# A change to a kernel

A Trainium2 kernel in raw Bass. Each change is traced through the code before it is run; then its result is given, and at the end why.

## The inputs

The reference program's inputs, by name, type and shape:

~~~text
L0_attn_x: float32 [2, 1024, 256]
L0_attn_Wq: float32 [256, 256]
L0_attn_Wk: float32 [256, 256]
L0_attn_Wv: float32 [256, 256]
L0_attn_Wp: float32 [256, 256]
L0_attn_bp: float32 [256]
L0_ffn_W_fc: float32 [1024, 256]
L0_ffn_W_proj: float32 [256, 1024]
L1_attn_wq_a: float32 [192, 256]
L1_attn_q_a_ln_w: float32 [192]
L1_attn_wq_b: float32 [3072, 192]
L1_attn_wkv_a: float32 [128, 256]
L1_attn_kv_a_ln_w: float32 [64]
L1_attn_wkv_b: float32 [4096, 64]
L1_attn_wo: float32 [256, 2048]
L1_ffn_w1: float32 [704, 256]
L1_ffn_w2: float32 [704, 256]
L1_ffn_w3: float32 [256, 704]
~~~

## The kernel

This version passes the check below. Parts that the changes do not touch are left out, as marked.

~~~python
import concourse.bass as bass
from concourse import mybir
from contextlib import ExitStack
F32 = mybir.dt.float32
F32R = mybir.dt.float32r
BF16 = mybir.dt.bfloat16
ALU = mybir.AluOpType
ACT = mybir.ActivationFunctionType
AX = mybir.AxisListType
P = 128
B, T, E = 2, 1024, 256
NT = T // P
KE = E // P
HALF = 512
# ... lines 15 to 22 left out
TOK_B = TOK_G // 2
# ... lines 24 to 29 left out
QL, KL = 192, 64
# ... lines 31 to 43 left out
class Phase:
# ... lines 45 to 48 left out
    def sem(self, name):
        s = self.ctx.enter_context(self.nc.semaphore(f"{self.tag}_{name}"))
        self.sems.append(s)
        return s
    def part(self, tag):
# ... lines 54 to 108 left out
def act_high(e, banks, units, turned, high):
    for u, (srcs, hi, _) in enumerate(units):
        e.wait_ge(turned, u + 1)
        m, n = srcs[0].shape[-1], srcs[0].shape[0] * len(srcs)
        e.activation(hi, banks[u % len(banks)][0:m, 0:n], ACT.Copy).then_inc(high, 1)
def dve_low(e, banks, units, high, low):
    for u, (srcs, hi, lo) in enumerate(units):
# ... lines 116 to 119 left out
        e.tensor_tensor(lo, banks[u % len(banks)][0:m, 0:n], hi[0:m].bitcast(F32), ALU.subtract).then_inc(low, 1)
# ... lines 121 to 155 left out
def weights0(nc, C, W, Wq, Wk, Wv, Wp, Wfc, Wproj):
    with Phase(nc, "w0") as ph:
# ... lines 158 to 198 left out
        with nc.Block() as block:
# ... lines 200 to 214 left out
            def _(e):
                link = chained(e, step)
                def ternary(src, dst, came, made):
# ... lines 218 to 226 left out
                    link(e.tensor_tensor(pos[:, :, :], pos[:, :, :], neg[:, :, :], ALU.subtract))
# ... lines 228 to 237 left out
def layer_norm_engines(ph, C, x, came, xn, xt_h, xt_l, banks):
# ... lines 239 to 247 left out
    def dve(e, link):
# ... lines 249 to 259 left out
        for tt in range(NT):
            e.tensor_scalar(xn[:, tt, :], x[:, tt, :], mv[:, tt, 0:1], rstd[:, tt:tt + 1],
                            ALU.subtract, ALU.mult).then_inc(S["xn_ready"], 1)
# ... lines 263 to 270 left out
def project0(ph, C, W, b, x_in, xt_h, xt_l, x, qk_d, v_d, bias, bp):
# ... lines 272 to 286 left out
    def sync(e):
# ... lines 288 to 291 left out
        for mt in range(4):
# ... lines 293 to 295 left out
            for part, stage in ((0, stage_h), (1, stage_l)):
                e.dma_start(qk_d[part, mt * P:(mt + 1) * P, bass.ds(b * T, T)], stage[:, mt, :].bitcast(F32)).then_inc(stored, 16)
# ... lines 298 to 310 left out
    def project_tensor(e, n):
# ... lines 312 to 317 left out
        if kind == "qk":
            m, t = slice(mt * P, (mt + 1) * P), slice(c * HALF, (c + 1) * HALF)
            ins = accumulate(e, bank[:, :], three_products(
                [(W.qk_h[:, k, m], W.qk_l[:, k, m], xt_h[:, k, t], xt_l[:, k, t]) for k in range(KE)]))
        else:
            for i in range(2):
                t = slice((2 * c + i) * P, (2 * c + i + 1) * P)
# ... lines 325 to 327 left out
    def project_scalar(e, n):
        kind, mt, c = jobs[n]
        e.wait_ge(product, n + 1)
        if kind == "qk":
            e.activation(stage_h[:, mt, c * HALF:(c + 1) * HALF], banks[n % 2][:, :], ACT.Copy,
                         scale=factor(mt)).then_inc(high, 1)
        else:
            e.activation(stage_v[:, c, :], banks[n % 2][:, :], ACT.Copy).then_inc(high, 1)
    def project_vector(e, n):
        kind, mt, c = jobs[n]
        if kind == "qk":
            e.wait_ge(high, n + 1)
            at = slice(c * HALF, (c + 1) * HALF)
            e.scalar_tensor_tensor(out=stage_l[:, mt, at], in0=banks[n % 2][:, :], scalar=factor(mt),
                                   in1=stage_h[:, mt, at].bitcast(F32), op0=ALU.mult,
                                   op1=ALU.subtract).then_inc(low, 1)
# ... lines 344 to 349 left out
def feed0(ph, C, W, before, b, xt_h, xt_l, x, bias, acc_d):
# ... lines 351 to 359 left out
        ph.sem(n) for n in ("up", "relu", "squared", "high", "low", "fourth", "joined"))
    down, sums, root, step, biased, added, out = (
        ph.sem(n) for n in ("down", "sums", "root", "step", "biased", "added", "out"))
# ... lines 363 to 366 left out
    def tensor(e):
        def lift(n):
# ... lines 369 to 371 left out
            t = slice(c * HALF, (c + 1) * HALF)
# ... lines 373 to 375 left out
        def drop(c):
# ... lines 377 to 379 left out
            for i in range(4):
                tt = 4 * c + i
                q = slice(i * P, (i + 1) * P)
# ... lines 383 to 398 left out
    def scalar(e):
        def round_h(n):
            c, m = jobs[n]
            e.wait_ge(squared, n + 1)
            e.activation(h_h[:, c, m, :], h[:, n % RING, :], ACT.Copy).then_inc(high, 1)
# ... lines 404 to 427 left out
    def vector(e):
        for tt in range(NT):
            e.tensor_tensor(x[:, tt, :], x[:, tt, :], bias[:, :], ALU.add).then_inc(biased, 1)
        def join(n):
            c, m = jobs[n]
            e.wait_ge(high, n + 1)
            e.tensor_tensor(h_l[:, c, m, :], h[:, n % RING, :], h_h[:, c, m, :].bitcast(F32),
                            ALU.subtract).then_inc(low, 1)
# ... lines 436 to 457 left out
    def sync(e):
        acc = acc_d[b].rearrange("(t p) m -> p t m", p=P)
        for n in range(NT // 2):
            t = slice(2 * n, 2 * n + 2)
# ... lines 462 to 496 left out
class Soft:
    def __init__(self, ph, core):
# ... lines 499 to 502 left out
        self.part = ph.sb("part", [P, NST])
# ... lines 504 to 517 left out
def softmax_dve(e, C, s, n, t, later):
# ... lines 519 to 521 left out
    if t < core.SI:
        c, hd, i = core.steps[t % core.SG]
# ... lines 524 to 527 left out
        if k0:
            so_far = s.part[:, k:k + 1]
# ... lines 530 to 539 left out
def evacuate(e, C, s, n, t, later, parity):
# ... lines 541 to 544 left out
    c, hd, i = core.steps[tt % core.SG]
# ... lines 546 to 548 left out
    for w in range(core.n_units(i)):
# ... lines 550 to 558 left out
        if parity:
            e.activation(dst, src, ACT.Copy).then_inc(mine, 1)
# ... lines 561 to 567 left out
        c, hd, i = core.steps[t % core.SG]
# ... lines 569 to 579 left out
    c, hd, i = core.steps[t % core.SG]
# ... lines 581 to 589 left out
        c, hd, i = core.steps[t % core.SG]
# ... lines 591 to 638 left out
def softmax_out(e, C, s, n, t, later, place):
    core = s.core
    tt = t - core.out_lag
    if (tt >= 0 or later) and tt < core.SI and (tt + 1) % core.per_chunk == 0:
# ... lines 643 to 645 left out
        e.activation(place(n, g, c), C.out[(g * NQC + c) % len(C.out)][:, 0:QC], ACT.Copy).then_inc(s.o_out, 1)
# ... lines 647 to 680 left out
        which = extra(at, g, t)
# ... lines 682 to 686 left out
    which = maxima_of(M_TURN, g, t)
# ... lines 688 to 699 left out
def attend0(nc, C, qk_d, v_d, ot_d, m_d):
    with Phase(nc, "a0") as ph:
        RM = 48
        raw = [ph.sb(f"raw_{n}", [P, H0, TOK_B]) for n in "qk"]
# ... lines 704 to 706 left out
        part = ph.sb("part", [P, G0, 4])
# ... lines 708 to 743 left out
        def rows(hd):
            return slice(64 * (hd // 2), 64 * (hd // 2) + 64)
        with nc.Block() as block:
            @block.sync
            def _(e):
                def load(g):
                    wait(e, ordered, 2 * g)
                    for m, parts in ((0, (0, 1, 0)), (1, (0, 0, 1))):
                        for blk in range(2):
                            for rep, part_ in enumerate(parts):
# ... lines 754 to 756 left out
                                e.dma_start(raw[m][r0:r0 + D0, :, :], src[:, :, at:at + TOK_B]).then_inc(landed[m], 16)
# ... lines 758 to 795 left out
            def _(e):
                def reorder(g):
                    wait(e, b_scored, (g - 2) * SLOTS)
                    for m in range(2):
                        e.wait_ge(landed[m], (g + 1) * 96)
                        src = raw[m][:, :, :].rearrange("p j t -> p t j")
# ... lines 802 to 815 left out
                e.memset(raw[0][:, :, :], 0.0).then_inc(cleared, 1)
# ... lines 817 to 833 left out
            def _(e):
                def free_a(*user):
                    r = AT_A[user] - len(a_banks)
                    if r >= 0:
# ... lines 838 to 840 left out
                        elif kind == "turn":
# ... lines 842 to 928 left out
            def _(e):
                def minimum(g, k):
# ... lines 931 to 934 left out
                    if i >= 4 and w == 0:
                        e.tensor_reduce(part[:, hd, i - 4:i - 3], bank[:, 0:n], AX.X, ALU.min).then_inc(a_maxed, 1)
                        return
                    so_far = -MASKED
                    if w:
                        e.wait_ge(a_maxed, g * SLOTS + k - 1)
                        so_far = part[:, hd, i - 4:i - 3]
# ... lines 942 to 944 left out
                def cut(g, c):
# ... lines 946 to 950 left out
                    e.tensor_tensor(m_hl[:, :, 1, :, :], src, m_hl[:, :, 0, :, :].bitcast(F32), ALU.subtract).then_inc(m_cut, 1)
# ... lines 952 to 959 left out
                e.memset(raw[1][:, :, :], -1.0).then_inc(cleared, 1)
# ... lines 961 to 976 left out
            def _(e):
# ... lines 978 to 985 left out
                def maxima_out(g, c):
                    e.wait_ge(m_turned, 2 * g + c + 1)
                    wait(e, m_saved, 16 * (2 * g + c))
                    e.activation(mt[:, :], bank_b("turn", g, c)[0:32, 0:P], ACT.Copy).then_inc(m_out, 1)
                def output(g, c):
                    e.wait_ge(pv, g * KEYS_B + (4, KEYS_B)[c])
                    wait(e, normed, 2 * g + 2 * c - 1)
                    e.activation(oraw[:, c, :], pv_bank[:, :], ACT.Copy).then_inc(o_out, 1)
# ... lines 994 to 1006 left out
def output0(ph, C, w_p, b, ot_d, acc_d, before):
# ... lines 1008 to 1016 left out
    def load(e):
        heads = ot_d[b * NG:(b + 1) * NG].rearrange("g p t -> p g t")
        for n in range(NT // 2):
            t = slice(2 * n * P, (2 * n + 2) * P)
# ... lines 1021 to 1029 left out
        for sem, value in before:
# ... lines 1031 to 1044 left out
def weights1(ph, C, W, wq_a, wkv_a, w1, w2, w3):
# ... lines 1046 to 1049 left out
    part = ph.sb("part", [P, 3])
# ... lines 1051 to 1084 left out
    def tensor(e):
        for m in range(3):
            e.wait_ge(parts, m + 1)
            e.matmul(C.banks[7][:, m:m + 1], C.ones[:, :], part[:, m:m + 1], start=True, stop=True).then_inc(totals, 1)
    def vector(e):
        link = chained(e, step)
        flat = [m[:, :, :].rearrange("p a c -> p (a c)") for m in mats]
        for m in range(3):
            e.wait_ge(came[m], 32 if m < 2 else 16)
            e.tensor_reduce(part[:, m:m + 1], flat[m], AX.X, ALU.add, apply_absolute_value=True).then_inc(parts, 1)
# ... lines 1095 to 1097 left out
        for m in range(3):
            link(e.tensor_scalar(neg[:, :], flat[m], -1.0, limit[:, m:m + 1], ALU.mult, ALU.is_gt))
            link(e.tensor_scalar(flat[m], flat[m], limit[:, m:m + 1], None, ALU.is_gt))
            link(e.tensor_tensor(flat[m], flat[m], neg[:, :], ALU.subtract))
# ... lines 1102 to 1118 left out
def fuse1(ph, C, W, before, q_ln, wq_b, wkv_b, wo, wf_d):
# ... lines 1120 to 1135 left out
    half = QL - P
    sizes = (P, half)
    turn_banks = C.banks[4:8]
    def load(e):
        e.dma_start(ln[:, 0:1], q_ln[0:P].rearrange("(p a) -> p a", a=1)).then_inc(came, 16)
        e.dma_start(ln[0:half, 1:2], q_ln[P:QL].rearrange("(p a) -> p a", a=1)).then_inc(came, 16)
        heads = wq_b.rearrange("(h r) l -> r h l", r=QHEAD)
        e.dma_start(nope[:, :, :], heads[0:NOPE, :, :]).then_inc(came, 16)
        for n, (hd, odd) in enumerate(((1, 0), (1, 1), (0, 0), (0, 1))):
# ... lines 1145 to 1150 left out
    def sync(e):
        for g in range(NG1):
# ... lines 1153 to 1155 left out
            for part in range(2):
                e.dma_start(wf_d[g][half * part:half * (part + 1), 2, :], wf[0:half, g % 2, 1, part, :]).then_inc(stored[g % 2], 16)
# ... lines 1158 to 1160 left out
        for sem, value in before.psum_free:
# ... lines 1162 to 1182 left out
    def vector(e):
        e.wait_ge(came, 16 * 9)
        for g in range(NG1):
# ... lines 1186 to 1191 left out
            for k, m in enumerate(sizes):
                e.wait_ge(high, 2 * g + k + 1)
                e.tensor_tensor(wf[0:m, g % 2, k, 1, :], f[0:m, g % 2, k, :], wf[0:m, g % 2, k, 0, :].bitcast(F32),
                                ALU.subtract).then_inc(low, 1)
    def scalar(e):
        for g in range(NG1):
            if g >= 2:
                e.wait_ge(stored[g % 2], 48 * (g // 2))
            for k, m in enumerate(sizes):
                e.wait_ge(scaled, 2 * g + k + 1)
                e.activation(wf[0:m, g % 2, k, 0, :], f[0:m, g % 2, k, :], ACT.Copy).then_inc(high, 1)
        act_high(e, turn_banks, units, turned, moved)
        for g in range(NG1):
            e.wait_ge(outp, g + 1)
            e.activation(W.wof[:, g, :], C.banks[2 + g % 2][:, 0:E], ACT.Copy).then_inc(kept, 1)
    return Programs(sync=load), Programs(sync=sync, tensor=tensor, vector=vector, scalar=scalar)
def project1(ph, C, W, b, acc_d, cos, sin, kv_ln, x, xt_h, xt_l, ql_h, ql_l, keys, v):
# ... lines 1209 to 1223 left out
    half = QL - P
    vs = ph.sb("vs", [P, NT, KL])
    units = [([qn[:, tt, k * P:(k + 1) * P] for tt in range(4 * c, 4 * c + 4)],
              ql_h[:, k, c * HALF:(c + 1) * HALF], ql_l[0:m, k, c * HALF:(c + 1) * HALF])
             for k, m in ((0, P), (1, half)) for c in range(NCH)]
# ... lines 1229 to 1238 left out
    def tensor(e):
        pe_ln(e)
        e.wait_ge(xt_ready, n_xt)
        for tt in range(NT):
            if tt >= 4:
                e.wait_ge(lat_out, tt - 3)
            t = slice(tt * P, (tt + 1) * P)
            accumulate(e, banks[tt % 4][:, 0:LAT], three_products(
                [(xt_h[:, k, t], xt_l[:, k, t], W.lat_h[:, k, :], W.lat_l[:, k, :]) for k in range(KE)])).then_inc(product, 1)
    def scalar(e):
        act_ln(e)
        for tt in range(NT):
            e.wait_ge(product, tt + 1)
            e.activation(lat[:, tt, :], banks[tt % 4][:, 0:LAT], ACT.Copy).then_inc(lat_out, 1)
# ... lines 1253 to 1265 left out
    def gpsimd(e):
        link = chained(e, pool_step)
        link(e.memset(ql_l[half:P, 1, :].bitcast(F32), 0.0))
# ... lines 1269 to 1274 left out
        for k, at in ((kk[0], KL), (kk[1], 0)):
            link(e.tensor_tensor(k[:, :, at:at + R], rot[:, 0, :, :], rot[:, 1, :, :], ALU.subtract))
# ... lines 1277 to 1294 left out
        for sem, value in before.psum_free:
# ... lines 1296 to 1302 left out
def feed1(ph, C, W, before, b, xt_h, xt_l, x, acc_d):
# ... lines 1304 to 1308 left out
        ph.sem(n) for n in ("up", "gated", "hidden", "high", "low", "down", "added", "out"))
# ... lines 1310 to 1312 left out
    def tensor(e):
        for sem, value in before.psum_free:
            e.wait_ge(sem, value)
        def lift(n):
            c, m = jobs[n]
            if n >= 2:
                e.wait_ge(hidden, n - 1)
            t = slice(c * HALF, (c + 1) * HALF)
            for j in range(2):
                w = [W.w12[:, k, (j * HT1 + m) * P:(j * HT1 + m + 1) * P] for k in range(KE)]
                ins = accumulate(e, up_banks[n % 2][j][:, :],
                                 [(w[k], xt[:, k, t]) for k in range(KE) for xt in (xt_h, xt_l)])
            ins.then_inc(up, 1)
        def drop(c):
            e.wait_ge(high, (c + 1) * HT1)
            e.wait_ge(low, (c + 1) * HT1)
            for i in range(4):
                tt = 4 * c + i
                q = slice(i * P, (i + 1) * P)
                accumulate(e, down_bank[tt][:, (tt % 2) * E:(tt % 2 + 1) * E],
                           [(hh[:, m, q], W.w3[:, m, :]) for m in range(HT1) for hh in (h_h, h_l)]).then_inc(down, 1)
        for n in range(len(jobs)):
            lift(n)
            if n >= HT1 and n % HT1 == 1:
                drop(n // HT1 - 1)
        drop(NCH - 1)
    def scalar(e):
        def round_h(n):
            c, m = jobs[n]
            e.wait_ge(hidden, n + 1)
            if c:
                e.wait_ge(down, 4)
            e.activation(h_h[:, m, :], h[:, n % RING, :], ACT.Copy).then_inc(high, 1)
        for n in range(len(jobs)):
            e.wait_ge(up, n + 1)
            if n >= RING:
                e.wait_ge(hidden, n - RING + 1)
            e.activation(gate[:, n % RING, :], up_banks[n % 2][0][:, :], ACT.Sigmoid).then_inc(gated, 1)
            if n >= 1:
                round_h(n - 1)
        round_h(len(jobs) - 1)
    def vector(e):
        def rest_h(n):
            c, m = jobs[n]
            e.wait_ge(high, n + 1)
            if c:
                e.wait_ge(down, 4)
            e.tensor_tensor(h_l[:, m, :], h[:, n % RING, :], h_h[:, m, :].bitcast(F32), ALU.subtract).then_inc(low, 1)
        for n in range(len(jobs)):
            e.wait_ge(gated, n + 1)
            if n >= RING:
                e.wait_ge(high, n - RING + 1)
                e.wait_ge(low, n - RING + 1)
            e.tensor_tensor(h[:, n % RING, :], up_banks[n % 2][1][:, :], gate[:, n % RING, :], ALU.mult).then_inc(hidden, 1)
            if n >= 1:
                rest_h(n - 1)
        rest_h(len(jobs) - 1)
        for tt in range(NT):
            e.wait_ge(down, tt + 1 if tt % 2 else tt + 2)
            e.tensor_tensor(x[:, tt, :], down_bank[tt][:, (tt % 2) * E:(tt % 2 + 1) * E], x[:, tt, :],
                            ALU.add).then_inc(added, 1)
    def sync(e):
        acc = acc_d[b].rearrange("(t p) m -> p t m", p=P)
        for n in range(NT // 2):
            t = slice(2 * n, 2 * n + 2)
            e.wait_ge(added, 2 * n + 2)
            e.dma_start(acc[:, t, :], x[:, t, :]).then_inc(out, 16)
        e.wait_ge(out, 16 * (NT // 2))
    made = Programs(tensor=tensor, scalar=scalar, vector=vector, sync=sync)
    made.psum_free = [(added, NT)]
    return made
PREP = 16
def attend1(nc, C, b, wf_d, rows_cos, rows_sin, ql_h, ql_l, keys, v, ot_d):
    core = Core(G1, NG1)
    assert core.SG == PREP
    with Phase(nc, "a1") as ph:
        s = Soft(ph, core)
        q = [[[ph.sb(f"q{u}{hd}{part}", [P, T], F32R) for part in "hl"] for hd in range(2)] for u in range(2)]
        wf = [ph.sb(f"wf{u}", [P, 3, 2 * P], F32R) for u in range(2)]
        raw, swap = ph.sb("raw", [P, T]), ph.sb("swap", [P, T])
        ct, st = ph.sb("ct", [P, T]), ph.sb("st", [P, T])
        ot = ph.sb("ot", [P, 2, T])
        tables = ph.sem("tables")
# ... lines 1396 to 1402 stand in the diff
        PE_ROWS = (slice(64, 128), slice(0, 64))
        LAT_ROWS = (slice(0, 64), slice(64, 128))
        def place(g, k):
            return C.banks[k % 4] if isinstance(g, int) and g == 0 else C.prep
        def prep_pe(e, g, u, k, later):
# ... lines 1408 to 1421 stand in the diff
            accumulate(e, place(g, k)[:, :], [
                (wf[u][:, a, m], x[:, kt, t])
                for a, kt, x in ((0, 0, ql_h), (0, 0, ql_l), (1, 0, ql_h), (2, 1, ql_h), (2, 1, ql_l))]).then_inc(lifted, 1)
        def wf_count(g, u):
            return (g - u) * 8 + 16
        def prep_act(e, g, u, k, later):
# ... lines 1428 to 1435 stand in the diff
                e.wait_ge(lifted, g * 4 + k + 1)
                t = slice((k - 2) * HALF, (k - 1) * HALF)
                for hd in range(2):
# ... lines 1439 to 1477 stand in the diff
            g = t // PREP
            return n * 2 + g + 1, (g + 1) % 2, at[t % PREP]
        with nc.Block() as block:
            @block.sync
            def _(e):
                def load(g, u, later):
                    if later:
# ... lines 1485 to 1494 stand in the diff
                load(0, 0, 0)
                e.dma_start(ct[:, :], rows_cos).then_inc(tables, 16)
                e.dma_start(st[:, :], rows_sin).then_inc(tables, 16)
                exchange(0)
                load(1, 1, 0)
                exchange(1)
                for n in range(1, NG1 // 2):
                    load(n * 2, 0, 1)
                    exchange(n * 2)
                    load(n * 2 + 1, 1, 1)
                    store(n * 2 - 2, 0)
                    exchange(n * 2 + 1)
                    store(n * 2 - 1, 1)
                for u in range(2):
                    store(NG1 - 2 + u, u)
                for u in range(2):
                    e.wait_ge(ot_out[u], 16 * (NG1 // 2))
            @block.tensor
            def _(e):
                def score(g, hd, i, k0, k1):
                    qh, ql = q[g][hd]
                    kh, kl = keys[hd]
                    a = slice(i * P, (i + 1) * P)
                    return [(qh[:, a], kh[:, k0:k1]), (ql[:, a], kh[:, k0:k1]), (qh[:, a], kl[:, k0:k1])]
                def value(g, hd, k):
                    return v[:, k, :]
# ... lines 1521 to 1528 stand in the diff
                        prep_pe(e, *nxt, True)
                for k in range(4):
                    prep_pe(e, 0, 0, k, False)
                core.iterate(e, slot, core.out_lag + 1)
            @block.vector
            def _(e):
                def slot(n, t, later, last):
                    softmax_dve(e, C, s, n, t, later)
                    nxt = next_pair(n, t, last, AT_DVE)
                    if nxt:
                        prep_dve(e, *nxt)
                for k in (2, 3):
                    prep_dve(e, 0, 0, k)
                e.wait_ge(tables, 32)
                for k in range(6):
                    rotate(e, 0, k)
                for k in (4, 5):
                    prep_dve(e, 0, 0, k)
                core.iterate(e, slot, core.out_lag + 1)
            @block.scalar
            def _(e):
                def place(n, g, c):
                    return ot[:, g % 2, c * QC:(c + 1) * QC]
                def slot(n, t, later, last):
                    wait_place(e, core, n, t, later, ot_out)
                    softmax_out(e, C, s, n, t, later, place)
                    softmax_act(e, C, s, n, t, later)
                    nxt = next_pair(n, t, last, AT_ACT)
                    if nxt:
                        prep_act(e, *nxt, True)
                for k in range(6):
                    prep_act(e, 0, 0, k, False)
                core.iterate(e, slot, core.out_lag + 1)
            @block.gpsimd
            def _(e):
                def slot(n, t, later, last):
                    if t < core.SI:
                        softmax_pool(e, s, n, t)
                    nxt = next_pair(n, t, last, AT_POOL)
                    if nxt:
                        g, _, k = nxt
                        rotate(e, g, k)
                e.wait_ge(tables, 32)
                core.iterate(e, slot, 0)
def output1(nc, C, W, b, ot_d, acc_d, out_d):
    with Phase(nc, "o1") as ph:
        x = ph.sb("x", [P, NT, E])
        ot = ph.sb("ot", [P, NG1, T])
        came = [ph.sem(f"came{i}") for i in range(NT)]
        product, added, out = (ph.sem(n) for n in ("product", "added", "out"))
        with nc.Block() as block:
            @block.sync
            def _(e):
                def pair(a, n):
                    return a[:, 2 * n:2 * n + 2, :]
                acc = acc_d[b].rearrange("(t p) m -> p t m", p=P)
                heads = ot_d[bass.ds(b * NG1, NG1)].rearrange("g p t -> p g t")
                for tt in range(NT):
                    t = slice(tt * P, (tt + 1) * P)
                    e.dma_start(ot[:, :, t], heads[:, :, t]).then_inc(came[tt], 16)
                    if tt % 2 == 0:
                        e.dma_start(pair(x, tt // 2), pair(acc, tt // 2)).then_inc(came[tt], 16)
                for n in range(NT // 2):
                    e.wait_ge(added, 2 * n + 2)
                    e.dma_start(pair(out_d[b].rearrange("(t p) m -> p t m", p=P), n), pair(x, n)).then_inc(out, 16)
                e.wait_ge(out, 16 * (NT // 2))
            @block.tensor
            def _(e):
                for tt in range(NT):
                    e.wait_ge(came[tt], 16 if tt % 2 else 32)
                    accumulate(e, C.banks[tt][:, 0:E],
                               [(ot[:, g, tt * P:(tt + 1) * P], W.wof[:, g, :]) for g in range(NG1)]).then_inc(product, 1)
            @block.vector
            def _(e):
                for tt in range(NT):
                    if tt % 2 == 0:
                        e.wait_ge(came[tt], 32)
                    e.wait_ge(product, tt + 1)
                    e.tensor_tensor(x[:, tt, :], C.banks[tt][:, 0:E], x[:, tt, :], ALU.add).then_inc(added, 1)
class Named:
    pass
def program(nc, x, Wq, Wk, Wv, Wp, bp, Wfc, Wproj, wq_a, q_ln, wq_b, wkv_a, kv_ln, wkv_b, wo, w1, w2, w3,
# ... lines 1611 to 1619 left out
    with ExitStack() as ctx:
# ... lines 1621 to 1633 left out
        with ExitStack() as layer:
# ... lines 1635 to 1638 left out
            with ExitStack() as dense:
# ... lines 1640 to 1649 left out
                with nc.Fori(0, B) as b:
                    with Phase(nc, "d0") as ph:
                        p = project0(ph.part("p0"), C, W, b, x_in, xt_h, xt_l, xb, qk_d, v_d, bias, bp)
                        run(nc, p, feed0(ph.part("f0"), C, W, p, b, xt_h, xt_l, xb, bias, acc_d))
# ... lines 1654 to 1659 left out
            with Phase(nc, "ww") as ph:
                w = weights1(ph.part("w1"), C, W, wq_a, wkv_a, w1, w2, w3)
                outputs = [output0(ph.part(f"o0b{b}"), C, w_p, b, ot_d, acc_d, w.psum_free) for b in range(B)]
                turn = w.turn([free for _, rest in outputs for free in rest.psum_free])
                load, fuse = fuse1(ph.part("fu"), C, W, turn, q_ln, wq_b, wkv_b, wo, wf_d)
                run(nc, w, outputs[0][0], outputs[1][0], load, outputs[0][1], outputs[1][1], turn, fuse)
            with nc.Fori(0, B) as b:
                with ExitStack() as batch:
# ... lines 1668 to 1670 left out
                    keys = [[bsb(f"k{i}{part}", [P, T], F32R) for part in "hl"] for i in range(2)]
                    v = bsb("v", [P, NT, KL])
                    with ExitStack() as dense:
# ... lines 1674 to 1677 left out
                        with Phase(nc, "d1") as ph:
                            p = project1(ph.part("p1"), C, W, b, acc_d, cos, sin, kv_ln, xb, xt_h, xt_l, ql_h, ql_l, keys, v)
                            f = feed1(ph.part("f1"), C, W, p, b, xt_h, xt_l, xb, acc_d)
                            run(nc, p, f, turn1(ph.part("t1"), C, p, f))
# ... lines 1682 to 1706 left out
~~~

## The check

Each version is built for the chip and then run in the instruction-level simulator with its race detector on. The run must end, and the outputs must be finite and agree with the reference within bounds. A version can fail by a data race, a semaphore race, a deadlock, NaN or inf, wrong values, a read of memory that it has not written, or a refusal by the build. The simulator fills memory that was never written with NaN and refuses most reads of bytes that still belong to an earlier tile. The race detector takes semaphore waits and drains, with what follows from them, as order. Queue order serves between TensorE's matmuls and transposes, except in the row-tile case below; on another engine it does not order a compute instruction's write after an earlier compute instruction's read, whatever the distance. It also counts as data races, when nothing orders them, two engines on one PSUM bank and 32-partition quadrant, reads included; two matmuls from different row tiles of one tiling mode into one bank and quadrant; and two Pool instructions in which different Q7 cores both read or both write the same 16 partitions, the cores being counted from each operand's start partition. A wait on an engine's compute instruction covers its earlier compute instructions. Most reads of SBUF or PSUM bytes last written under another tensor's name are refused, padding included.

## Change 1, to the kernel above

~~~diff
--- before.py
+++ after.py
@@ -1396,7 +1396,7 @@
         wf_in, ot_out = [ph.sem("wf_in0"), ph.sem("wf_in1")], [ph.sem("ot_out0"), ph.sem("ot_out1")]
         lifted = ph.sem("lifted")
         raw_out = ph.sem("raw_out")
-        swapped = ph.sem("swapped")
+        swapped = [ph.sem("swapped0"), ph.sem("swapped1")]
         roped = ph.sem("roped")
         qhi = ph.sem("qhi")
         qlo = ph.sem("qlo")
@@ -1408,14 +1408,14 @@
             if k == 0:
                 e.wait_ge(wf_in[u], wf_count(g, u))
                 if later:
-                    e.wait_ge(qlo, g * 6)
+                    e.wait_ge(qlo, g * 8)
             elif not later:
                 pass
             elif k <= 2:
                 e.wait_ge(raw_out, g * 2 + k)
             else:
-                e.wait_ge(qhi, g * 6 + 2)
-                e.wait_ge(qlo, g * 6 + 2)
+                e.wait_ge(qhi, g * 8 + 2)
+                e.wait_ge(qlo, g * 8 + 2)
             c = k % 2
             m = slice(P, 2 * P) if k < 2 else slice(0, P)
             t = slice(c * HALF, (c + 1) * HALF)
@@ -1428,8 +1428,8 @@
             if k < 2:
                 e.wait_ge(lifted, g * 4 + k + 1)
                 if later and k == 0:
-                    e.wait_ge(qhi, g * 6)
-                    e.wait_ge(qlo, g * 6)
+                    e.wait_ge(qhi, g * 8)
+                    e.wait_ge(qlo, g * 8)
                 t = slice(k * HALF, (k + 1) * HALF)
                 e.activation(raw[:, t], place(g, k)[:, :], ACT.Copy).then_inc(raw_out, 1)
             elif k < 4:
@@ -1439,39 +1439,40 @@
                     r = LAT_ROWS[hd]
                     e.activation(q[u][hd][0][r, t], place(g, k)[r, :], ACT.Copy).then_inc(qhi, 1)
             else:
-                hd = k - 4
-                r = PE_ROWS[hd]
-                e.wait_ge(roped, g * 6 + 6)
-                e.activation(q[u][hd][0][r, :], raw[r, :], ACT.Copy).then_inc(qhi, 1)
+                half = k - 4
+                t = slice(half * HALF, (half + 1) * HALF)
+                e.wait_ge(roped, g * 6 + 3 * half + 3)
+                for hd in range(2):
+                    r = PE_ROWS[hd]
+                    e.activation(q[u][hd][0][r, t], raw[r, t], ACT.Copy).then_inc(qhi, 1)
         def prep_dve(e, g, u, k):
-            if k < 4:
-                e.wait_ge(qhi, g * 6 + 2 * (k - 1))
-                t = slice((k - 2) * HALF, (k - 1) * HALF)
-                for hd in range(2):
+            e.wait_ge(qhi, g * 8 + 2 * (k - 1))
+            half = k % 2
+            t = slice(half * HALF, (half + 1) * HALF)
+            for hd in range(2):
+                if k < 4:
                     r = LAT_ROWS[hd]
-                    e.tensor_tensor(q[u][hd][1][r, t], place(g, k)[r, :], q[u][hd][0][r, t].bitcast(F32),
-                                    ALU.subtract).then_inc(qlo, 1)
-            else:
-                hd = k - 4
-                r = PE_ROWS[hd]
-                e.wait_ge(qhi, g * 6 + 5 + hd)
-                e.tensor_tensor(q[u][hd][1][r, :], raw[r, :], q[u][hd][0][r, :].bitcast(F32),
-                                ALU.subtract).then_inc(qlo, 1)
+                    whole = place(g, k)[r, :]
+                else:
+                    r = PE_ROWS[hd]
+                    whole = raw[r, t]
+                e.tensor_tensor(q[u][hd][1][r, t], whole, q[u][hd][0][r, t].bitcast(F32), ALU.subtract).then_inc(qlo, 1)
         def rotate(e, g, k):
-            t = slice((k % 2) * HALF, (k % 2 + 1) * HALF)
-            if k < 2:
-                e.wait_ge(swapped, (g + 1) * 64)
+            half, part = k // 3, k % 3
+            t = slice(half * HALF, (half + 1) * HALF)
+            if part == 0:
+                e.wait_ge(swapped[half], (g + 1) * 64)
                 e.tensor_tensor(swap[:, t], swap[:, t], st[:, t], ALU.mult).then_inc(roped, 1)
-            elif k < 4:
-                e.wait_ge(raw_out, g * 2 + 2)
+            elif part == 1:
+                e.wait_ge(raw_out, g * 2 + half + 1)
                 e.tensor_tensor(raw[:, t], raw[:, t], ct[:, t], ALU.mult).then_inc(roped, 1)
             else:
                 e.wait_ge(roped, g * 6 + k)
                 e.tensor_tensor(raw[:, t], raw[:, t], swap[:, t], ALU.add).then_inc(roped, 1)
-        AT_PE = {0: 0, 2: 1, 4: 2, 6: 3}
-        AT_ACT = {0: 0, 2: 1, 4: 2, 6: 3, 12: 4, 13: 5}
-        AT_DVE = {5: 2, 7: 3, 13: 4, 14: 5}
-        AT_POOL = {4: 0, 5: 1, 6: 2, 7: 3, 8: 4, 9: 5}
+        AT_PE = {0: 0, 1: 1, 3: 2, 5: 3}
+        AT_ACT = {0: 0, 1: 1, 3: 2, 5: 3, 6: 4, 9: 5}
+        AT_DVE = {4: 2, 6: 3, 7: 4, 10: 5}
+        AT_POOL = {2: 0, 3: 1, 4: 2, 5: 3, 6: 4, 7: 5}
         def next_pair(n, t, last, at):
             if t >= core.SI or t % PREP not in at or (last and t >= PREP):
                 return None
@@ -1485,10 +1486,12 @@
                         e.wait_ge(lifted, (g - 1) * 4)
                     e.dma_start(wf[u][:, :, :].bitcast(F32), wf_d[g]).then_inc(wf_in[u], 16)
                 def exchange(g):
-                    e.wait_ge(raw_out, (g + 1) * 2)
-                    for r in range(0, P, 64):
-                        e.dma_start(swap[r:r + 32, :], raw[r + 32:r + 64, :]).then_inc(swapped, 16)
-                        e.dma_start(swap[r + 32:r + 64, :], raw[r:r + 32, :]).then_inc(swapped, 16)
+                    for half in range(2):
+                        t = slice(half * HALF, (half + 1) * HALF)
+                        e.wait_ge(raw_out, 2 * g + half + 1)
+                        for r in range(0, P, 64):
+                            e.dma_start(swap[r:r + 32, t], raw[r + 32:r + 64, t]).then_inc(swapped[half], 16)
+                            e.dma_start(swap[r + 32:r + 64, t], raw[r:r + 32, t]).then_inc(swapped[half], 16)
                 def store(g, u):
                     e.wait_ge(s.o_out, (g + 1) * NQC)
                     e.dma_start(ot_d[b * NG1 + g], ot[:, u, :]).then_inc(ot_out[u], 16)
@@ -1521,8 +1524,8 @@
                 def slot(n, t, later, last):
                     if t < core.SI and t % PREP == 0:
                         g = t // PREP
-                        e.wait_ge(qhi, (n * 2 + g + 1) * 6)
-                        e.wait_ge(qlo, (n * 2 + g + 1) * 6)
+                        e.wait_ge(qhi, (n * 2 + g + 1) * 8)
+                        e.wait_ge(qlo, (n * 2 + g + 1) * 8)
                     softmax_pe(e, C, s, n, t, later, score, value, KL)
                     nxt = next_pair(n, t, last, AT_PE)
                     if nxt:
~~~

### Trace

1. The diff, hunk by hunk.
- Semaphores: `swapped` becomes two, `swapped0` and `swapped1`, made by `ph.sem`.
- `prep_pe`: thresholds on `qhi` and `qlo` go from `g * 6` to `g * 8`.
- `prep_act`: k=0 has the same change. k=4,5 now copy a column half of `raw` for both heads instead of one head whole, and wait `roped` at `g * 6 + 3 * half + 3`.
- `prep_dve`: all four k wait `qhi >= g * 8 + 2 * (k - 1)`, then subtract a half for two heads.
- `rotate`: order becomes swap, raw, add for half 0, then the same for half 1.
- `AT_*`: slots move earlier.
- `exchange`: eight half-width DMAs, a wait per half.
- PE slot start: waits times 8.

2. Do the counts per unit fit? `qhi`: k=2,3 give 2 each, k=4,5 give 2 each, so 8. `qlo` is the same, 8. `raw_out` 2, `lifted` 4, `roped` 6. `swapped[half]`: r takes 0 and 64, two DMAs each, 4 × 16 = 64 per unit, against `(g + 1) * 64`. PE at unit U = 2n+g waits 8(U+1): unit 0 needs 8, unit 1 needs 16. All consistent. Each list entry goes through `ph.sem`, which appends to `self.sems` as before.

3. Unit 0 by hand. ACT: k=0,1 write `raw` halves (`raw_out` 1, 2); k=2 copies two row groups (`qhi` 2), k=3 (`qhi` 4). DVE: k=2 waits 2, k=3 waits 4, subtracting from banks 2 and 3 after ACT has left each. DVE then waits `tables` 32 and rotates: k=0 `swapped[0]` 64, k=1 `raw_out` 1, k=2 `roped` 2, k=3 `swapped[1]` 64, k=4 `raw_out` 2, k=5 `roped` 5. ACT k=4 waits `roped` 3 and k=5 waits 6, bringing `qhi` to 6 and 8. DVE k=4 waits 6, k=5 waits 8. No engine awaits something behind itself: exchange(0) needs only `raw_out`, and sync reaches it after two table loads with no wait. The unit completes.

4. Can ACT read `raw` half 0 while DVE multiplies half 1? Columns 0–511 against 512–1023 are disjoint bytes. The same goes for the DMAs: `swap[r:r + 32, t]` and `raw[r + 32:r + 64, t]` stay inside the half.

5. Does the in-place `raw` multiply overtake the exchange that reads `raw`? Part 1 has only `raw_out, g * 2 + half + 1`. But part 0 of the same half precedes it on that engine and has waited `swapped[half]` for the full 64. Per the Trainium skill's DMA page, data has landed only at the full 16 per DMA; a sum over four could be spoiled only by later DMAs filling it, and the next unit's DMAs into that semaphore start after `raw_out` of the next unit. 64 therefore means all four reads are over.

6. Does the add see both products? k=2 waits 6g+2 and k=5 waits 6g+5; the latter covers k=3 and k=4 of the same engine. For g=1 on Pool the base 6 comes from DVE; Pool's `swapped[0] >= 128` follows ACT k=0 of unit 1, which waited `qhi` 8, itself behind `roped` 6. The increments of two engines do not mix. Pool operands all start at partition 0 with 128 rows, so a Q7 core handles its own 16, and the dependent add waits anyway.

7. Reuse of `raw` and `swap` by the next unit. ACT k=0 waits `qhi` and `qlo` at 8g, so DVE's final read of `raw` half 1 (`qlo` 8g) and ACT's own are over; k=1 follows on the same engine after those waits. Swap: exchange(g) half 0 waits `raw_out` 2g+1, which lies behind that same wait, hence behind the adds counted in `roped`. Half 1 lies later still. No write reaches a byte still being read.

8. The prep bank, one bank for later units. PE k=1 waits `raw_out` 2g+1 (ACT read k=0), k=2 waits 2g+2, k=3 waits `qhi` and `qlo` 8g+2, thus both ACT copies and both DVE subtractions of k=2. k=0 of the next waits `qlo` 8(g+1). DVE k=3 waits 8g+4, after both ACT copies of k=3. ACT and DVE never share the bank at once.

9. Overwriting `q[u]` still being scored? With earlier slots, ACT k=2 now comes at slot 3. It waits `lifted`, `g * 4 + k + 1`, given by PE at its slot 3, after all scores of the earlier unit that used the same u. The Trainium skill's tensor page has matmuls complete in program order, so that wait covers the old reads. PE_ROWS copies follow on ACT; DVE's `q` low parts follow `qhi`.

10. Deadlock through the new slots? Dependencies in slot order: PE0→ACT0→PE1→ACT1→PE3→ACT3→DVE4→PE5→ACT5→DVE6. Sync half 0 after ACT0, half 1 after ACT1; Pool2..Pool7; ACT6 needs `roped` 3 from Pool4, ACT9 needs 6 from Pool7; DVE7 needs ACT6, DVE10 needs ACT9; PE16 needs DVE10. Slots never run backwards. The tightest is PE1 on ACT0, where the distance shrank from two to one. It would break only if ACT's slot 0 softmax needed PE work after PE's slot 1 prep; the visible lags (`tt = t - core.out_lag`) look backward, though the softmax bodies are left out.

11. Sync queue order: exchange(3) stands behind store(0), which needs unit 0's output, at slot 15 + `out_lag`; exchange(3) is wanted near slot 32. In the unchanged queue load(4), wanted at slot 48, stands behind store(1), at slot 31 + `out_lag`. So both ask the same lag of about 16, and the old order already lives within it. The two halves add only a wait on ACT1.

12. Operand legality. Row slices 0:64 and 64:128 start both SBUF inputs of the DVE subtraction, `raw[r, t]` and `q[u][hd][0][r, t]`, in one quadrant, and the output too. For k<4 the input from PSUM is one tensor of 512 fp32, one bank. Each half is 512 columns wide on both sides. The full `q` is covered: 4 row/half pieces for LAT and 4 for PE per head pair, so no unwritten bytes reach a score.

13. Weighing. Counts, reuse and order all close. The riskiest new access is the in-place multiply of a `raw` half beside the half-wise exchange, closed by `e.wait_ge(swapped[half], (g + 1) * 64)`. The residual doubt is the unseen softmax order around PE slot 1. The forecast is a pass.

Verdict before the run: it passes the check (chance of passing: 90 in 100).

### Result

The version passed the check. It also gave the right result on a Trainium2 chip.

## Why change 1 passed

A near version failed with a semaphore race:

~~~text
SemaphoreRace: DVE (I-9983) waits for semaphore $108 a1_swapped >= 64, which can be met by SP (I-7583) (incremented it to 16), SP (I-7584) (incremented it to 32), SP (I-7585) (incremented it to 48), SP (I-7586) (incremented it to 64) and also by SP (I-7588) (incremented it to 80), SP (I-7589) (incremented it to 96), SP (I-7590) (incremented it to 112), SP (I-7591) (incremented it to 128): on hardware the wait may pass after either.
~~~

From that version to this one:

~~~diff
--- before.py
+++ after.py
@@ -1397,5 +1397,5 @@
         lifted = ph.sem("lifted")
         raw_out = ph.sem("raw_out")
-        swapped = ph.sem("swapped")
+        swapped = [ph.sem("swapped0"), ph.sem("swapped1")]
         roped = ph.sem("roped")
         qhi = ph.sem("qhi")
@@ -1462,5 +1462,5 @@
             t = slice(half * HALF, (half + 1) * HALF)
             if part == 0:
-                e.wait_ge(swapped, (2 * g + half + 1) * 64)
+                e.wait_ge(swapped[half], (g + 1) * 64)
                 e.tensor_tensor(swap[:, t], swap[:, t], st[:, t], ALU.mult).then_inc(roped, 1)
             elif part == 1:
@@ -1491,6 +1491,6 @@
                         e.wait_ge(raw_out, 2 * g + half + 1)
                         for r in range(0, P, 64):
-                            e.dma_start(swap[r:r + 32, t], raw[r + 32:r + 64, t]).then_inc(swapped, 16)
-                            e.dma_start(swap[r + 32:r + 64, t], raw[r:r + 32, t]).then_inc(swapped, 16)
+                            e.dma_start(swap[r:r + 32, t], raw[r + 32:r + 64, t]).then_inc(swapped[half], 16)
+                            e.dma_start(swap[r + 32:r + 64, t], raw[r:r + 32, t]).then_inc(swapped[half], 16)
                 def store(g, u):
                     e.wait_ge(s.o_out, (g + 1) * NQC)
~~~

The change splits the row exchange into halves. Both halves' DMAs can be in flight together, since `exchange` waits only `raw_out` between them. The easiest break was the count that `rotate` waits on.

In the near version all eight DMAs of a unit raised one `swapped`, and unit 0's half 0 waited for 64. The message shows it: I-7583 to I-7586 raise it to 64, and I-7588 to I-7591 go on to 128, so the DVE wait (I-9983) could be met by either group. The skill's DMA page gives the hardware ground: a DMA's engines finish independently, and a later DMA's early increments can fill the count. `swap` or `raw` could then be multiplied in place while a half 0 DMA still runs (not run on a chip).

Here `.then_inc(swapped[half], 16)` and `e.wait_ge(swapped[half], (g + 1) * 64)` give each half its own count: four DMAs, 64 per unit. The next unit's DMAs on that semaphore start only after its `raw_out`. That lies behind `qhi` and `qlo` at `g * 8`, and so behind the `roped` count that follows the earlier wait. The `raw` multiply comes after part 0 of the same half on the same engine, so the exchange's reads of `raw` are over too.

The trace in hindsight. The forecast was right. Step 5 decided it: 64 on a half's own semaphore means its four DMAs are done, and step 7 orders the next unit's refill.

Step 11 is false in "The two halves add only a wait on ACT1": the old `exchange` already waited `(g + 1) * 2`, which ACT's k=1 gives (slot 2 before the change, slot 1 after it); the added wait is `2 * g + 1`, given by ACT's k=0 in slot 0.

Step 10 is false in "The tightest is PE1 on ACT0": ACT0 on PE0 has distance zero, and PE5 on DVE4 is also one slot. Its "It would break only if" is therefore too narrow: DVE's slot 4 softmax needing PE work after PE's slot 5 prep would break it too.

Step 10 rested on left-out softmax bodies, and step 11 on an unprinted `out_lag`; the pass settles both for the simulator, and the chip run gave the right result.

To carry over. When one group of DMAs is split into parts that can be in flight together, check that each part waited on separately has its own semaphore, and that the next round's DMAs on it start only after the earlier wait has passed or after the DMAs it counts have completed.
